# A change to a kernel

A Trainium2 kernel in raw Bass. Each change is traced through the code before it is run; then its result is given, and at the end why.

## The inputs

From the reference program:

~~~python
kernel_name = 'mk_cond_resid_d4_seqx_r4_1d0675'
~~~

The reference program's inputs, by name, type and shape:

~~~text
x: float32 [32, 256, 256]
cond_512: float32 [32, 128]
L0_cond_down_project: float32 [256, 64]
L0_cond_down_gamma: float32 [128, 64]
L0_cond_down_beta: float32 [128, 64]
L0_cond_up_project: float32 [64, 256]
L0_cond_up_gamma: float32 [128, 256]
L0_cond_up_beta: float32 [128, 256]
L1_cond_weight: float32 [256, 256]
L1_cond_bias: float32 [256]
L1_cond_affine_w: float32 [256, 128]
L1_cond_affine_b: float32 [256]
L2_cond_k_aff_w: float32 [256, 128]
L2_cond_k_aff_b: float32 [256]
L2_cond_k_w: float32 [256, 256]
L2_cond_k_b: float32 [256]
L2_cond_o_aff_w: float32 [256, 128]
L2_cond_o_aff_b: float32 [256]
L2_cond_o_w: float32 [256, 256]
L2_cond_o_b: float32 [256]
L3_cond_W_dec: float32 [128, 7710]
L3_cond_b_dec: float32 [7710]
L3_cond_V: float32 [30, 256]
~~~

## The kernel

This version passes the check below. Parts that the changes do not touch are left out, as marked.

~~~python
from contextlib import ExitStack
import numpy as np
import concourse.bass as bass
from concourse import mybir
F32 = mybir.dt.float32
ALU = mybir.AluOpType
ACT = mybir.ActivationFunctionType
AX = mybir.AxisListType
P = 128
C = 2
H, DH = 16, 16
G = 8
NG = 32
NQ = 4
NC = 4
CLAMP = 256.0
EPS = 1e-8
SETUP = 11392
UNROLL = 6
PA_STYLE1, PA_STYLEK, PA_DEMOD1, PA_N = 0, 2, 4, 6
PB_STYLEO, PB_DEMODO, PB_ULAST, PB_U = 0, 2, 4, 5
def build(nc, xT, condT, from_cond, w3T, columns, dproj, uproj, kb, wdec, bdec, bdec_last, vmat, ident, outT):
    B, _, _, S = xT.shape
    D = C * P
    HID = uproj.shape[0]
    K = vmat.shape[0]
    CD = condT.shape[0]
    GAIN = float(np.float32(1.0) / np.sqrt(CD).astype(np.float32))
    SCALE = 1.0 / float(np.sqrt(DH))
    KP = HID // 2 + 2
    PB_N = PB_U + C * K
    NROW = 2 * HID + 2 * D + D
    R_DG, R_DB, R_UG, R_UB, R_DK = 0, HID, 2 * HID, 2 * HID + D, 2 * HID + 2 * D
    W = C * S
    assert W == 512 and S == 2 * P and D == H * DH
    with ExitStack() as ctx:
        def sb(name, shape, dt=F32):
            return ctx.enter_context(nc.sbuf_tensor(name, shape, dt))
        def psum(name):
            return ctx.enter_context(nc.psum_tensor(name, [P, W], F32))
        def sem(name):
            return ctx.enter_context(nc.semaphore(name))
        rows_dram = nc.dram_tensor("rows_dram", [B, NROW], F32).ap()
        v_dram = nc.dram_tensor("v_dram", [2, P, W], F32).ap()
# ... lines 45 to 50 left out
        afb, b1s, obs = cols[:, 0:3], cols[:, 3], cols[:, 4]
        bds, bdl = sb("bds", [P, C, K]), sb("bdl", [P, 1])
        vms = sb("vms", [P, D])
# ... lines 54 to 56 left out
        pa, pb = sb("pa", [P, PA_N]), sb("pb", [P, 2, PB_N])
        wd, wu = sb("wd", [P, C, HID]), sb("wu", [HID, D])
        w1, wk, wo = sb("w1", [P, C, D]), sb("wk", [P, 2, C, D]), sb("wo", [P, 2, C, D])
# ... lines 60 to 62 left out
        x2 = sb("x2", [P, UNROLL, W])
        kx = sb("kx", [P, W])
# ... lines 65 to 71 left out
        sc, ex, pr, on, ot, zz, xo0 = (su[:, (D + 1) * K + W * n:(D + 1) * K + W * (n + 1)] for n in range(7))
        xo = [xo0, su[:, 0:W]]
        x3 = sb("x3", [P, 2, W])
        rr = sb("rr", [P, S])
# ... lines 76 to 84 left out
        def setup_columns(at, n):
            return su[:, at:at + n * C * B].rearrange("p (n c b) -> p n c b", n=n, c=C)
# ... lines 87 to 91 left out
        ps_h, ps_f, ps_1, ps_k = (psum(n) for n in ("ps_h", "ps_f", "ps_1", "ps_k"))
        ps_o = ps_k
        ps_g = ctx.enter_context(nc.psum_tensor("ps_g", [P, 4, W], F32))
        ps_s, ps_t, ps_a, ps_l = (ps_g[:, n, :] for n in range(4))
        LOW, LOWP = slice(HID, HID + K), slice(HID, HID + KP)
# ... lines 97 to 102 left out
        out_st = [sem("out_st0"), sem("out_st1")]
# ... lines 104 to 107 left out
        pa_ready, pb_ready, w1_ready, wo_ready = sem("pa_ready"), sem("pb_ready"), sem("w1_ready"), sem("wo_ready")
# ... lines 109 to 111 left out
        down_done, up_done, l1_done, key_done = sem("down_done"), sem("up_done"), sem("l1_done"), sem("key_done")
        hid_ready, x1_ready, y1_ready, yc_ready, x2_ready = (
            sem("hid_ready"), sem("x1_ready"), sem("y1_ready"), sem("yc_ready"), sem("x2_ready"))
        kx_ready, ct_ready, km_ready, vt_ready = sem("kx_ready"), sem("ct_ready"), sem("km_ready"), sem("vt_ready")
        s_done, max_ready, sd_ready, ex_ready = sem("s_done"), sem("max_ready"), sem("sd_ready"), sem("ex_ready")
        sum_ready, inv_ready, pr_ready = sem("sum_ready"), sem("inv_ready"), sem("pr_ready")
        pt_ready, am_ready = sem("pt_ready"), sem("am_ready")
        av_done, on_ready, t_done, ot_ready = sem("av_done"), sem("on_ready"), sem("t_done"), sem("ot_ready")
        o_done, z_ready, x3_ready = sem("o_done"), sem("z_ready"), sem("x3_ready")
        r_done, rr_ready, l3_done, xo_ready = sem("r_done"), sem("rr_ready"), sem("l3_done"), sem("xo_ready")
        def after(eng, s, b, per=1):
            if isinstance(b, int) and b < 0:
                return
            eng.wait_ge(s, (b + 1) * per if per > 1 else b + 1)
        def pair_count(b, par):
            return (b - par) * 8 + 16
        def quarters_count(b, slot):
            return (b - slot) * (8 * NQ) + 16 * NQ
        N_SMALL = 7
# ... lines 131 to 133 left out
        FIRST, LAST = 8, 26
        assert (LAST - FIRST) % UNROLL == 0 and LAST + 5 < B
        def has(b):
            return not isinstance(b, int) or 0 <= b < B
        def steps(eng, step):
            for i in range(-4, FIRST):
                step(i, i % UNROLL)
            with eng.Fori(FIRST, LAST - UNROLL + 1, UNROLL) as i:
                for j in range(UNROLL):
                    step(i + j, (FIRST + j) % UNROLL)
            for i in range(LAST, B + 2):
                step(i, i % UNROLL)
        block = ctx.enter_context(nc.Block())
        @block.sync
        def _(sp):
            sp.dma_start(cond[:, :], condT).then_inc(ld_cond, 16)
            sp.dma_start(fcs[:, 0:3 * D], from_cond[:, 0:3 * D]).then_inc(ld_cond, 16)
            sp.dma_start(cols[:, :, :], columns).then_inc(ld_cond, 16)
            sp.dma_start(w3s[:, :, :, :], w3T).then_inc(ld_w3, 16)
            small = [(dpj[:, :, :], dproj), (upj[:, :], uproj), (kbr[:, :], kb.to_broadcast([P, D])),
                     (bds[:, :, :], bdec), (bdl[LOW, :], bdec_last), (vms[LOW, :], vmat), (idn[:, :], ident)]
            assert len(small) == N_SMALL
            sp.wait_ge(zero_m, 1)
            for dst, src in small:
                sp.dma_start(dst, src).then_inc(ld_small, 16)
            sp.dma_start(xin[:, 0, :], xT[0].rearrange("p c s -> p (c s)")).then_inc(x_in[0], 16)
            sp.dma_start(xin[:, 1, :], xT[1].rearrange("p c s -> p (c s)")).then_inc(x_in[1], 16)
            sp.wait_ge(su_act, SA_ROWS)
            sp.dma_start(rows_dram[:, 0:R_DK], rows[:, 0:R_DK]).then_inc(rows_out, 16)
            sp.wait_ge(su_dve, SU_ROWS)
            sp.dma_start(rows_dram[:, R_DK:], rows[:, R_DK:]).then_inc(rows_out, 16)
            sp.wait_ge(rows_out, 32)
            def load(b, par):
                after(sp, x1_ready, b - 2)
                sp.dma_start(xin[:, par, :], xT[b].rearrange("p c s -> p (c s)")).then_inc(x_in[par], 16)
                if b >= 4:
                    after(sp, wk_ready, b - 2)
                after(sp, wd_ready, b - 2)
                after(sp, wu_ready, b - 2)
                sp.dma_start(bc[:, par, :], rows_dram[b:b + 1, :].to_broadcast([P, NROW])).then_inc(bc_in[par], 16)
            load(2, 0)
            load(3, 1)
            def keys_to_diagonal(b, slot):
                after(sp, ct_ready, b)
                after(sp, s_done, b - 2)
                for q in range(2):
                    for a in range(2):
                        part = slice(64 * q + a, 64 * q + 64, 2)
                        sp.dma_start(bk[part, slot, 2 * q + a, :], ct[part, :]).then_inc(bk_in[slot], 16)
            def values_out(b, slot):
                after(sp, vt_ready, b)
                if b >= 2:
                    sp.wait_ge(bv_in[slot], quarters_count(b - 2, slot))
                sp.dma_start(v_dram[slot], vt[:, slot, :]).then_inc(v_out[slot], 16)
            def values_to_diagonal(b, slot):
                sp.wait_ge(v_out[slot], pair_count(b, slot))
                after(sp, av_done, b - 2)
                by_quadrant = v_dram[slot].rearrange("(q r) (c f) -> c r q f", q=NQ, c=NC)
                for c in range(NC):
                    sp.dma_start(bv[32 * c:32 * c + 32, slot, c, :].rearrange("r (q f) -> r q f", q=NQ), by_quadrant[c]).then_inc(bv_in[slot], 16)
            sp.wait_ge(zero_k, 1)
            sp.wait_ge(zero_v, 1)
            keys_to_diagonal(0, 0)
            values_out(0, 0)
            for b in range(1, B):
                if b + 3 < B:
                    load(b + 3, (b + 1) % 2)
                keys_to_diagonal(b, b % 2)
                values_to_diagonal(b - 1, (b - 1) % 2)
                values_out(b, b % 2)
            values_to_diagonal(B - 1, (B - 1) % 2)
        @block.tensor
        def _(pe):
            pe.wait_ge(ld_cond, 16 * 3)
            for n in range(3):
                for c in range(C):
                    mm = pe.matmul(ps_h[:, (n * C + c) * B:(n * C + c + 1) * B], afs[n][:, c * P:(c + 1) * P],
                                   cond[:, :], start=True, stop=True, skip_group_check=True)
            mm.then_inc(su_pe, 1)
            first, second = (cond[:, b:b + 1].to_broadcast([CD, P]) for b in range(2))
            pe.wait_ge(ld_gamma, 16)
            pe.matmul(ps_f[:, 0:2 * HID], first, gbd, start=True, stop=True)
            pe.matmul(ps_1[:, :], first, gbu, start=True, stop=True).then_inc(su_pe, 1)
            pe.wait_ge(su_act, SA_SQK)
            pe.wait_ge(su_dve, SU_STY2)
            for c in range(C):
                mm = pe.matmul(ps_g[0:B, 0, 0:D], sty2[:, 1, c, :], x3[:, 0, c * D:(c + 1) * D],
                               start=(c == 0), stop=(c == C - 1))
            mm.then_inc(su_pe, 1)
            pe.matmul(ps_g[0:B, 1, 0:2 * HID], cond[:, :], gbd, start=True, stop=True)
            pe.matmul(ps_g[0:B, 2, :], cond[:, :], gbu, start=True, stop=True).then_inc(su_pe, 1)
            pe.wait_ge(su_act, SA_SQ)
            pe.wait_ge(ld_small, 16 * N_SMALL)
            def second_scales():
                pe.wait_ge(su_act, SA_ROWS)
                pe.matmul(ps_g[:, 2, 0:2 * HID], second, gbd, start=True, stop=True)
                pe.matmul(ps_l, second, gbu, start=True, stop=True).then_inc(su_pe, 1)
            def first_key_demodulations():
                pe.wait_ge(su_dve, SU_ROWS)
                for b in range(2):
                    mm = pe.matmul(ps_g[:, 0, b * D:(b + 1) * D], idn[0:B, b:b + 1].to_broadcast([B, P]), rows[:, R_DK:R_DK + D],
                                   start=True, stop=True)
                mm.then_inc(su_pe, 1)
            def variances(out, n, sq):
                for o in range(C):
                    for c in range(C):
                        mm = pe.matmul(out[:, o * B:(o + 1) * B], sq[:, c * D + o * P:c * D + (o + 1) * P], sty2[:, n, c, :],
                                       start=(c == 0), stop=(c == C - 1), skip_group_check=True)
                mm.then_inc(su_pe, 1)
            def decoder(c):
                pe.wait_ge(ld_wdec[c], 16 * 4)
                after(pe, dec_turned, c - 1)
                of_half = wds[:, c * P * K:(c + 1) * P * K].rearrange("p (q h n) -> p q h n", q=4, h=2)
                for h in range(2):
                    for q in range(4):
                        mm = pe.matmul(ps_g[32 * q:32 * q + 32, 2 + h, 0:16 * K], cond[:, :],
                                       of_half[:, q, h, :], start=True, stop=True, skip_group_check=True)
                mm.then_inc(dec_done, 1)
            def decoder_last():
                pe.matmul(ps_h[LOW, 0:B], wds[:, D * K:(D + 1) * K], cond[:, :], start=True, stop=True,
                          skip_group_check=True).then_inc(su_pe, 1)
            def last_row(b):
                return min(b, B - 1) if isinstance(b, int) else b
            def down_and_l3_in(b, par, b3, slot):
                if has(b):
                    after(pe, wd_ready, b)
                    pe.wait_ge(x_in[par], pair_count(b, par))
                    after(pe, hid_ready, b - 1)
                if has(b3):
                    after(pe, pb_ready, b3)
                    after(pe, x3_ready, b3)
                    after(pe, rr_ready, b3 - 1)
                for c in range(C):
                    if has(b):
                        for n in range(HID // 32):
                            mm = pe.matmul(ps_h[32 * n:32 * n + 32, 0:S], wd[:, c, 32 * n:32 * n + 32], xin[:, par, c * S:(c + 1) * S],
                                           start=(c == 0), stop=(c == C - 1), skip_group_check=True)
                        if c == C - 1:
                            mm.then_inc(down_done, 1)
                    if has(b3):
                        mm = pe.matmul(ps_h[LOW, 0:S], pb[:, slot, PB_U + c * K:PB_U + (c + 1) * K], x3[:, slot, c * S:(c + 1) * S],
                                       start=(c == 0), stop=(c == C - 1), skip_group_check=True)
                        if c == C - 1:
                            mm.then_inc(r_done, 1)
            def up_and_l3_out(b, b3):
                if has(b):
                    after(pe, wu_ready, b)
                    after(pe, hid_ready, b)
                    after(pe, x1_ready, b - 1)
                if has(b3):
                    after(pe, rr_ready, b3)
                    after(pe, xo_ready, b3 - 1)
                for c in range(C):
                    if has(b):
                        mm = pe.matmul(ps_f[:, c * S:(c + 1) * S], wu[:, c * P:(c + 1) * P], hid[:, :],
                                       start=True, stop=True, skip_group_check=True)
                        if c == C - 1:
                            mm.then_inc(up_done, 1)
                    if has(b3):
                        mm = pe.matmul(ps_l[:, c * S:(c + 1) * S], vms[LOWP, c * P:(c + 1) * P], rr[LOWP, :],
                                       start=True, stop=True, skip_group_check=True)
                        if c == C - 1:
                            mm.then_inc(l3_done, 1)
            def l1(b):
                after(pe, w1_ready, b)
                after(pe, x1_ready, b)
                after(pe, y1_ready, b - 1)
                for o in range(C):
                    for c in range(C):
                        mm = pe.matmul(ps_1[:, o * S:(o + 1) * S], w1[:, c, o * P:(o + 1) * P],
                                       x1[:, c * S:(c + 1) * S], start=(c == 0), stop=(c == C - 1),
                                       skip_group_check=True)
                mm.then_inc(l1_done, 1)
            def key(b, slot, par):
                after(pe, wk_ready, b)
# ... lines 309 to 311 left out
                for a in range(2):
                    for c in range(C):
                        mm = pe.matmul(ps_k[:, a * D:(a + 1) * D], x2[:, slot, c * S + a * P:c * S + (a + 1) * P],
                                       wk[:, par, c, :], start=(c == 0), stop=(c == C - 1), skip_group_check=True)
                mm.then_inc(key_done, 1)
            def scores(b, slot):
                after(pe, km_ready, b)
                pe.wait_ge(bk_in[slot], quarters_count(b, slot))
                after(pe, sd_ready, b - 1)
                for m in range(NG // NC):
                    for c in range(NC):
                        g = c * (NG // NC) + m
                        mm = pe.matmul(ps_s[32 * c:32 * c + 32, m * NQ * H:(m + 1) * NQ * H], km[:, 2 * H * g:2 * H * (g + 1)],
                                       bk[:, slot, :, H * g:H * g + H], start=True, stop=True, skip_group_check=True)
                mm.then_inc(s_done, 1)
            def attend(b, slot):
                pe.wait_ge(bv_in[slot], quarters_count(b, slot))
                after(pe, am_ready, b)
                after(pe, on_ready, b - 1)
                after(pe, dec_turned, min(b, 1))
                for m in range(NG // NQ):
                    for q in range(NQ):
                        g, v = m * NQ + q, q * (NG // NQ) + m
                        mm = pe.matmul(ps_a[32 * q:32 * q + 32, m * NC * DH:(m + 1) * NC * DH], am[:, 2 * H * g:2 * H * (g + 1)],
                                       bv[:, slot, :, DH * v:DH * v + DH], start=True, stop=True, skip_group_check=True)
                mm.then_inc(av_done, 1)
            def turn(b):
                after(pe, on_ready, b)
                after(pe, ot_ready, b - 1)
                for c in range(C):
                    for a in range(2):
                        mm = pe.transpose(ps_t[:, c * S + a * P:c * S + (a + 1) * P], on[:, a * D + c * P:a * D + (c + 1) * P], idn[:, :])
                mm.then_inc(t_done, 1)
            def out_proj(b, par):
                after(pe, wo_ready, b)
                after(pe, ot_ready, b)
                after(pe, z_ready, b - 1)
                after(pe, kx_ready, last_row(b + 3))
                for o in range(C):
                    for c in range(C):
                        mm = pe.matmul(ps_o[:, o * S:(o + 1) * S], wo[:, par, c, o * P:(o + 1) * P],
                                       ot[:, c * S:(c + 1) * S], start=(c == 0), stop=(c == C - 1),
                                       skip_group_check=True)
                mm.then_inc(o_done, 1)
            def fill(i, j):
                down_and_l3_in(i + 4, j % 2, i - 2, j % 2)
                if i == -4:
                    variances(ps_k, 0, x2[:, 0, :])
                if i == -2:
                    decoder(0)
                if has(i + 1):
                    scores(i + 1, (j + 1) % 2)
                up_and_l3_out(i + 4, i - 2)
                if has(i + 3):
                    key(i + 3, (j + 3) % UNROLL, (j + 1) % 2)
                if i == -4:
                    second_scales()
                l1(i + 4)
                if i == -4:
                    first_key_demodulations()
                    pe.wait_ge(bc1_ready, 2)
                    variances(ps_t, 2, x2[:, 1, :])
            def step(i, j):
                if i == B:
                    out_proj(i - 1, (j + 1) % 2)
                if i == 2:
                    pe.wait_ge(su_dve, SU_LAST)
                if has(i + 4) or has(i - 2):
                    down_and_l3_in(i + 4, j % 2, i - 2, j % 2)
                if has(i + 1):
                    scores(i + 1, (j + 1) % 2)
                if i == B - 1:
                    attend(i, j % 2)
                if has(i - 1) and i < B:
                    out_proj(i - 1, (j + 1) % 2)
                if has(i) and i < B - 1:
                    attend(i, j % 2)
                if has(i + 4) or has(i - 2):
                    up_and_l3_out(i + 4, i - 2)
                if has(i + 3):
                    key(i + 3, (j + 3) % UNROLL, (j + 1) % 2)
                if has(i):
                    turn(i)
                if has(i + 4):
                    l1(i + 4)
                if i == 0:
                    after(pe, on_ready, 0)
                    decoder(1)
                    decoder_last()
            for i in range(-4, 0):
                fill(i, i % UNROLL)
            for i in range(0, B + 2):
                step(i, i % UNROLL)
        @block.scalar
        def _(act):
            def load_decoder(c):
                ends = [c * P * K + n * 32 * K for n in range(4)] + [P * K if c == 0 else (D + 1) * K]
                for at, end in zip(ends, ends[1:]):
                    act.dma_start(wds[:, at:end], wdec[:, at:end]).then_inc(ld_wdec[c], 16)
            act.dma_start(fcs[:, 3 * D:], from_cond[:, 3 * D:]).then_inc(ld_gamma, 16)
            act.wait_ge(ld_w3, 16)
            act.activation(x3[:, 0, :], wks[:, :, :].rearrange("p c d -> p (c d)"), ACT.Square).then_inc(su_act, 1)
            act.activation(x2[:, 0, :], w1s[:, :, :].rearrange("p c d -> p (c d)"), ACT.Square)
            act.activation(x2[:, 1, :], wos[:, :, :].rearrange("p c d -> p (c d)"), ACT.Square).then_inc(su_act, 1)
            load_decoder(0)
            act.wait_ge(su_pe, SP_BC0)
            act.copy(bc[:, 0, 0:2 * HID], ps_f[:, 0:2 * HID])
            act.copy(bc[:, 0, R_UG:R_UG + 2 * D], ps_1[:, :]).then_inc(bc0_ready, 1)
            act.wait_ge(su_dve, SU_VARK)
            act.activation(rk1[:, :], rk0[:, :], ACT.Sqrt).then_inc(su_act, 1)
            act.wait_ge(su_pe, SP_ROWS)
            act.copy(rows[:, 0:2 * HID], ps_g[0:B, 1, 0:2 * HID])
            act.copy(rows[:, R_UG:R_UG + 2 * D], ps_g[0:B, 2, :]).then_inc(su_act, 1)
            def put_styles():
                act.wait_ge(su_dve, SU_STY)
                act.copy(pa_all[:, :, PA_STYLE1:PA_STYLE1 + 2].rearrange("p b c -> p c b"), sty[:, 0, :, :])
                act.copy(pa_all[:, :, PA_STYLEK:PA_STYLEK + 2].rearrange("p b c -> p c b"), sty[:, 1, :, :])
                act.copy(pb_all[:, :, PB_STYLEO:PB_STYLEO + 2].rearrange("p b c -> p c b"), sty[:, 2, :, :]).then_inc(su_act, 1)
                act.wait_ge(su_act, SA_STY)
                act.copy(pa[:, 0:PA_DEMOD1], pa_all[:, 0, 0:PA_DEMOD1]).then_inc(su_act, 1)
            def put_demodulation():
                act.wait_ge(su_dve, SU_DEMOD1)
                act.copy(pa[:, PA_DEMOD1:], pa_all[:, 0, PA_DEMOD1:]).then_inc(pa_ready, 1)
            def root(n, su):
                act.wait_ge(su_dve, su)
                act.activation(dt1[:, n, :, :], dem[:, n, :, :], ACT.Sqrt).then_inc(su_act, 1)
            def store(b, par):
                after(act, xo_ready, b)
                act.dma_start(outT[bass.ds(b, 1), :, :, :].rearrange("o p c s -> p (o c s)"), xo[par]).then_inc(out_st[par], 16)
            def mask_keys(b):
                if isinstance(b, int) and b == 0:
                    act.wait_ge(su_dve, SU_PAIR)
                after(act, ct_ready, b)
                after(act, s_done, b - 1)
                for x in range(2):
                    ins = act.activation(km[:, :].rearrange("p (u x h) -> p x u h", x=2, h=H)[:, x], ct[:, :].rearrange("p (u h) -> p u h", h=H), ACT.Copy, scale=odd[:, x:x + 1])
                ins.then_inc(km_ready, 1)
# ... lines 449 to 462 left out
            def first_wo():
                act.wait_ge(su_act, SA_STY)
                act.copy(pb[:, 0, 0:PB_DEMODO], pb_all[:, 0, 0:PB_DEMODO]).then_inc(pb0_ready, 1)
                act.wait_ge(pb0_ready, 1)
                scale_wo(0)
            def first_demodulation():
                act.wait_ge(su_dve, SU_DEMODO)
                act.copy(pb[:, 0, PB_DEMODO:PB_ULAST], pb_all[:, 0, PB_DEMODO:PB_ULAST]).then_inc(pb0_ready, 1)
                act.wait_ge(pb0_ready, 2)
            def first_decoder():
                act.wait_ge(dec_out, 2)
                act.wait_ge(su_dve, SU_LAST)
                act.copy(pb[:, 0, PB_ULAST:], pb_all[:, 0, PB_ULAST:]).then_inc(pb_ready, 1)
            def make_wo(b, par):
                after(act, r_done, b - 2)
                after(act, rr_ready, b - 2)
                act.copy(pb[:, par, :], pb_all[:, bass.ds(b, 1), :].rearrange("p o n -> p (o n)")).then_inc(pb_ready, 1)
                after(act, pb_ready, b)
                after(act, o_done, b - 2)
                scale_wo(par)
            def scale_wo(par):
                for c in range(C):
                    ins = act.activation(wo[:, par, c, :], wos[:, c, :], ACT.Copy, scale=pb[:, par, PB_STYLEO + c:PB_STYLEO + c + 1])
                ins.then_inc(wo_ready, 1)
            def relu(b):
                after(act, down_done, b)
                after(act, up_done, b - 1)
                act.activation(hid[:, :], ps_h[0:HID, 0:S], ACT.Relu).then_inc(hid_ready, 1)
            def y(b):
                after(act, l1_done, b)
                after(act, pa_ready, b)
                after(act, yc_ready, b - 1)
                for c in range(C):
                    ins = act.activation(y1[:, c * S:(c + 1) * S], ps_1[:, c * S:(c + 1) * S], ACT.Identity,
                                         scale=pa[:, PA_DEMOD1 + c:PA_DEMOD1 + c + 1], bias=b1s[:, c:c + 1])
                ins.then_inc(y1_ready, 1)
            def mask_probs(b):
                after(act, pt_ready, b)
                after(act, av_done, b - 1)
                for x in range(2):
                    ins = act.activation(am[:, :].rearrange("p (u x h) -> p x u h", x=2, h=H)[:, x], pt[:, :].rearrange("p (u h) -> p u h", h=H), ACT.Copy, scale=pair[:, x:x + 1])
                ins.then_inc(am_ready, 1)
            def exp(b):
                after(act, sd_ready, b)
                after(act, pr_ready, b - 1)
                after(act, sum_ready, b - 1)
                act.activation(ex, sc, ACT.Exp, scale=SCALE).then_inc(ex_ready, 1)
            def take_turned(b):
                after(act, t_done, b)
                after(act, o_done, b - 1)
                act.copy(ot, ps_t).then_inc(ot_ready, 1)
            def z(b, par):
                after(act, o_done, b)
                after(act, x3_ready, b - 1)
                for c in range(C):
                    ins = act.activation(zz[:, c * S:(c + 1) * S], ps_o[:, c * S:(c + 1) * S], ACT.Identity,
                                         scale=pb[:, par, PB_DEMODO + c:PB_DEMODO + c + 1], bias=obs[:, c:c + 1])
                ins.then_inc(z_ready, 1)
            def r(b, par):
                after(act, r_done, b)
                after(act, l3_done, b - 1)
                if isinstance(b, int) and b == 0:
                    act.wait_ge(zero_m, 3)
                act.activation(rr[LOW, :], ps_h[LOW, 0:S], ACT.Identity, bias=pb[LOW, par, PB_ULAST:PB_ULAST + 1]).then_inc(rr_ready, 1)
            def fill(i, j):
                relu(i + 4)
                if i == -4:
                    put_styles()
                put_parameters(i + 4)
                make_w1(i + 4)
                if i == -3:
                    root(1, SU_VARO)
                if i == -4:
                    load_decoder(1)
                    root(0, SU_VAR1)
                    act.wait_ge(su_pe, SP_BC1)
                    act.copy(bc[:, 1, 0:2 * HID], ps_g[:, 2, 0:2 * HID]).then_inc(bc1_ready, 1)
                    act.copy(bc[:, 1, R_UG:R_UG + 2 * D], ps_l).then_inc(bc1_ready, 1)
                    put_demodulation()
                if has(i + 1):
                    exp(i + 1)
                    mask_keys(i + 2)
                y(i + 4)
                if i == -3:
                    mask_keys(0)
                if i == -1:
                    mask_probs(0)
            def step(i, j):
                if isinstance(i, int) and i < 0:
                    fill(i, j)
                    return
                if isinstance(i, int) and i == B:
                    z(i - 1, (j + 1) % 2)
                if has(i + 4):
                    put_parameters(i + 4)
                if has(i + 4):
                    relu(i + 4)
                if has(i - 2):
                    r(i - 2, j % 2)
                if has(i + 4):
                    make_w1(i + 4)
                if has(i + 1):
                    exp(i + 1)
                if isinstance(i, int) and i == 1:
                    first_demodulation()
                if has(i - 1) and not (isinstance(i, int) and i == B):
                    z(i - 1, (j + 1) % 2)
                if has(i + 2):
                    mask_keys(i + 2)
                if isinstance(i, int) and i == 0:
                    first_wo()
                if isinstance(i, int) and i == 1:
                    first_decoder()
                if has(i) and not (isinstance(i, int) and i == 0):
                    make_wo(i, j % 2)
                if has(i):
                    take_turned(i)
                if has(i + 1):
                    mask_probs(i + 1)
                if has(i - 2):
                    store(i - 2, j % 2)
                if has(i + 4):
                    y(i + 4)
            steps(act, step)
            for par in range(2):
                act.wait_ge(out_st[par], 16 * B // 2)
        @block.gpsimd
        def _(pool):
            pool.memset(vms[:, :], 0.0).then_inc(zero_m, 1)
            pool.memset(pb_all[:, :, PB_ULAST:PB_N], 0.0).then_inc(zero_m, 1)
            pool.memset(rr[:, :], 0.0).then_inc(zero_m, 1)
            pool.memset(bk[:, :, :, :], 0.0).then_inc(zero_k, 1)
            def make_x2(b, slot):
                after(pool, yc_ready, b)
                after(pool, x1_ready, b)
                after(pool, x3_ready, b - UNROLL)
                after(pool, key_done, b - UNROLL)
                pool.tensor_tensor(x2[:, slot, :], x1[:, :], yc[:, :], ALU.add).then_inc(x2_ready, 1)
            def decoder_bias(c):
                pool.wait_ge(dec_turned, c + 1)
                pool.wait_ge(ld_small, 16 * N_SMALL)
                dst = pb_all[:, :, PB_U + c * K:PB_U + (c + 1) * K]
                pool.tensor_tensor(dst, dst, bds[:, c, :].unsqueeze(1).to_broadcast([P, B, K]), ALU.add).then_inc(dec_out, 1)
            def probs(b):
                after(pool, inv_ready, b)
                after(pool, ex_ready, b)
                after(pool, pt_ready, b - 1)
                pool.tensor_tensor(pr.rearrange("p (u j) -> p u j", j=H), ex.rearrange("p (u j) -> p u j", j=H),
                                   sinv[:, :].unsqueeze(2).to_broadcast([P, NG, H]), ALU.mult).then_inc(pr_ready, 1)
            def make_x3(b, slot, par):
                after(pool, z_ready, b)
                after(pool, x2_ready, b)
                after(pool, xo_ready, b - 2)
                pool.tensor_tensor(x3[:, par, :], x2[:, slot, :], zz, ALU.add).then_inc(x3_ready, 1)
            def make_wk(b, par):
                after(pool, pa_ready, b)
# ... lines 619 to 621 left out
                pool.tensor_tensor(wk[:, par, :, :], wks[:, :, :], bc[:, par, R_DK:R_DK + D].unsqueeze(1).to_broadcast([P, C, D]),
                                   ALU.mult).then_inc(wk_half, 1)
                after(pool, wk_half, b - 4)
                pool.tensor_tensor(wk[:, par, :, :], wk[:, par, :, :], pa[:, PA_STYLEK:PA_STYLEK + C].unsqueeze(2).to_broadcast([P, C, D]),
# ... lines 626 to 639 left out
            def scale_up(b, par):
                row = bc[:, par, :]
                if isinstance(b, int) and b == 1:
                    pool.wait_ge(bc1_ready, 2)
                after(pool, up_done, b - 1)
                pool.tensor_tensor(wu[:, :], upj[:, :], row[0:HID, R_UG:R_UG + D], ALU.mult).then_inc(wu_half, 1)
                after(pool, wu_half, b)
                pool.tensor_tensor(wu[:, :], wu[:, :], row[0:HID, R_UB:R_UB + D], ALU.add).then_inc(wu_ready, 1)
            def fill(i, j):
                scale_down(i + 5, (j + 1) % 2)
                scale_up(i + 5, (j + 1) % 2)
                if has(i + 1):
                    probs(i + 1)
                make_x2(i + 4, (j + 4) % UNROLL)
                if i == -1:
                    decoder_bias(0)
            def step(i, j):
                if isinstance(i, int) and i < 0:
                    fill(i, j)
                    return
                if has(i + 4):
                    make_wk(i + 4, j % 2)
                if has(i + 3) and not (isinstance(i, int) and i == 0):
                    make_x2(i + 3, (j + 3) % UNROLL)
                if isinstance(i, int) and i == 1:
                    decoder_bias(1)
                if has(i + 5):
                    scale_down(i + 5, (j + 1) % 2)
                if has(i + 1):
                    probs(i + 1)
                if has(i - 1):
                    make_x3(i - 1, (j - 1) % UNROLL, (j + 1) % 2)
                if has(i + 5):
                    scale_up(i + 5, (j + 1) % 2)
            pool.wait_ge(ld_small, 16 * N_SMALL)
            pool.wait_ge(bc0_ready, 1)
            scale_down(0, 0)
            scale_up(0, 0)
            pool.memset(bv[:, :, :, :], 0.0).then_inc(zero_v, 1)
            steps(pool, step)
        @block.vector
        def _(dve):
            count = [0]
            def setup(ins):
                count[0] += 1
                ins.then_inc(su_dve, 1)
                dve.wait_ge(su_dve, count[0])
            dve.wait_ge(su_pe, SP_STY)
            dve.wait_ge(ld_cond, 16 * 3)
            styles = ps_h[:, 0:3 * C * B].rearrange("p (n c b) -> p n c b", n=3, c=C)
# ... lines 690 to 698 left out
            def newton(var, root, tmp, out):
                yield dve.reciprocal(tmp, root)
                yield dve.tensor_tensor(root, tmp, tmp, ALU.mult)
                yield dve.scalar_tensor_tensor(out=root, in0=root, scalar=-0.5, in1=var, op0=ALU.mult, op1=ALU.mult)
                yield dve.scalar_tensor_tensor(out=out, in0=root, scalar=1.5, in1=tmp, op0=ALU.add, op1=ALU.mult)
# ... lines 704 to 710 left out
            def variances(n, ps, made):
                dve.wait_ge(su_pe, made)
                setup(dve.tensor_scalar(dem[:, n, :, :].rearrange("p c b -> p (c b)"), ps[:, 0:C * B], EPS, None, ALU.add))
# ... lines 714 to 724 left out
            def output_variances():
                variances(1, ps_t, SP_VARO)
                assert count[0] == SU_VARO
            def output_demodulation():
                demodulation(1, SA_ROOTO, pb_all[:, :, PB_DEMODO:PB_DEMODO + 2])
                assert count[0] == SU_DEMODO
# ... lines 731 to 736 left out
            def decoder_last():
                dve.wait_ge(zero_m, 2)
                dve.wait_ge(ld_small, 16 * N_SMALL)
                dve.wait_ge(su_pe, SP_LAST)
                setup(dve.tensor_scalar(pb_all[LOW, :, PB_ULAST], ps_h[LOW, 0:B], bdl[LOW, 0:1], None, ALU.add))
                assert count[0] == SU_LAST
# ... lines 743 to 767 left out
            def clip(b):
                after(dve, y1_ready, b)
                after(dve, x2_ready, b - 1)
                dve.tensor_scalar(yc[:, :], y1[:, :], -CLAMP, CLAMP, ALU.max, ALU.min).then_inc(yc_ready, 1)
# ... lines 772 to 777 left out
            def turn_keys(b, slot):
                after(dve, kx_ready, b)
                after(dve, km_ready, b - 1)
                if not isinstance(b, int) or b >= 1:
                    dve.wait_ge(bk_in[1 - slot], quarters_count(b - 1, 1 - slot))
                dve.transpose(ct[:, :].rearrange("p (u h) -> p h u", h=H),
                              kx[:, :].rearrange("p (a h d) -> p h d a", a=2, h=H)).then_inc(ct_ready, 1)
            def turn_values(b, slot):
                after(dve, kx_ready, b)
                if not isinstance(b, int) or b >= 2:
                    dve.wait_ge(v_out[slot], pair_count(b - 2, slot))
                dve.transpose(vt[:, slot, :].rearrange("p (u d) -> p d u", d=DH),
                              kx[:, :].rearrange("p (a j d) -> p d j a", a=2, j=H)).then_inc(vt_ready, 1)
            def softmax_max(b):
                after(dve, s_done, b)
                dve.tensor_reduce(smax[:, :], ps_s.rearrange("p (u j) -> p u j", j=H), AX.X, ALU.max).then_inc(max_ready, 1)
            def softmax_shift(b):
                after(dve, max_ready, b)
                after(dve, ex_ready, b - 1)
                dve.tensor_tensor(sc.rearrange("p (u j) -> p u j", j=H), ps_s.rearrange("p (u j) -> p u j", j=H),
                                  smax[:, :].unsqueeze(2).to_broadcast([P, NG, H]), ALU.subtract).then_inc(sd_ready, 1)
            def softmax_sum(b):
                after(dve, ex_ready, b)
                dve.tensor_reduce(ssum[:, :], ex.rearrange("p (u j) -> p u j", j=H), AX.X, ALU.add).then_inc(sum_ready, 1)
            def softmax_inverse(b):
                after(dve, sum_ready, b)
                after(dve, pr_ready, b - 1)
                dve.reciprocal(sinv[:, :], ssum[:, :]).then_inc(inv_ready, 1)
            def turn_probs(b):
                after(dve, pr_ready, b)
                after(dve, am_ready, b - 1)
                dve.transpose(pt[:, :].rearrange("p (v e) -> p v e", e=2 * H),
                              pr.rearrange("p (v a j) -> p v j a", a=2, j=H)).then_inc(pt_ready, 1)
            def turn_attended(b):
                after(dve, av_done, b)
                after(dve, t_done, b - 1)
                dve.transpose(on.rearrange("p (r h d) -> p d r h", r=2, h=H),
                              ps_a.rearrange("p (m c d) -> p d c m", c=NC, d=DH)).then_inc(on_ready, 1)
            def make_out(b, par):
                after(dve, l3_done, b)
                after(dve, x3_ready, b)
                if not isinstance(b, int) or b >= 2:
                    dve.wait_ge(out_st[par], (b - par) * 8)
                dve.tensor_tensor(xo[par], x3[:, par, :], ps_l, ALU.add).then_inc(xo_ready, 1)
            def fill(i, j):
                if i == -2:
                    turn_decoder(0)
                if has(i + 1):
                    softmax_max(i + 1)
                    softmax_shift(i + 1)
                make_x1(i + 4, j % 2)
                if i == -4:
                    first_demodulation()
                if has(i + 1):
                    softmax_sum(i + 1)
                    softmax_inverse(i + 1)
                make_wk(i + 4, j % 2)
                if has(i + 1):
                    turn_probs(i + 1)
                if has(i + 3):
                    take_keys(i + 3)
                if i == -1:
                    clip(i + 4)
                if has(i + 3):
                    turn_keys(i + 3, (j + 1) % 2)
                if i == -3:
                    output_demodulation()
                if i < -1:
                    clip(i + 4)
                if i == -4:
                    rows_of_pairs()
                    output_variances()
                if has(i + 3):
                    turn_values(i + 3, (j + 1) % 2)
            def step(i, j):
                if isinstance(i, int) and i < 0:
                    fill(i, j)
                    return
                if has(i + 3) and not (isinstance(i, int) and i == 0):
                    clip(i + 3)
                if isinstance(i, int) and i == 1:
                    turn_decoder(1)
                    decoder_last()
                if has(i + 1):
                    softmax_max(i + 1)
                    softmax_shift(i + 1)
                if has(i + 1):
                    softmax_sum(i + 1)
                    softmax_inverse(i + 1)
                if has(i):
                    turn_attended(i)
                if has(i + 4):
                    make_x1(i + 4, j % 2)
                if has(i - 2):
                    make_out(i - 2, j % 2)
                if has(i + 1):
                    turn_probs(i + 1)
                if has(i + 3):
                    take_keys(i + 3)
                    turn_keys(i + 3, (j + 1) % 2)
                    turn_values(i + 3, (j + 1) % 2)
            steps(dve, step)
def kernel(x, cond_512, L0_cond_down_project, L0_cond_down_gamma, L0_cond_down_beta, L0_cond_up_project,
           L0_cond_up_gamma, L0_cond_up_beta, L1_cond_weight, L1_cond_bias, L1_cond_affine_w, L1_cond_affine_b,
           L2_cond_k_aff_w, L2_cond_k_aff_b, L2_cond_k_w, L2_cond_k_b, L2_cond_o_aff_w, L2_cond_o_aff_b,
           L2_cond_o_w, L2_cond_o_b, L3_cond_W_dec, L3_cond_b_dec, L3_cond_V):
    import numpy as _np
    import concourse.bacc as _bacc
    from concourse import mybir as _mybir
    from concourse.bass_utils import run_bass_kernel_spmd as _run
    B, S, D = x.shape
    K = L3_cond_V.shape[0]
    def chunks(w):
        w = _np.asarray(w)
        return w.reshape(D // 128, 128, -1).transpose(1, 0, 2)
    def column(v):
        return _np.asarray(v).reshape(D // 128, 128).T
    arrays = {
        "xT": _np.asarray(x).transpose(0, 2, 1).reshape(B, D // 128, 128, S).transpose(0, 2, 1, 3),
        "condT": _np.asarray(cond_512).T,
        "from_cond": _np.concatenate([_np.asarray(L1_cond_affine_w).T, _np.asarray(L2_cond_k_aff_w).T,
                                      _np.asarray(L2_cond_o_aff_w).T, _np.asarray(L0_cond_down_gamma),
                                      _np.asarray(L0_cond_down_beta), _np.asarray(L0_cond_up_gamma),
                                      _np.asarray(L0_cond_up_beta)], 1),
        "w3T": _np.stack([chunks(_np.asarray(w).T) for w in (L1_cond_weight, L2_cond_k_w, L2_cond_o_w)], 1),
        "columns": _np.stack([column(v) for v in (L1_cond_affine_b, L2_cond_k_aff_b, L2_cond_o_aff_b,
                                                  L1_cond_bias, L2_cond_o_b)], 1),
        "dproj": chunks(L0_cond_down_project),
        "uproj": _np.asarray(L0_cond_up_project),
        "kb": _np.asarray(L2_cond_k_b).reshape(1, D),
        "wdec": _np.asarray(L3_cond_W_dec),
        "bdec": chunks(_np.asarray(L3_cond_b_dec)[:D * K].reshape(D, K)),
        "bdec_last": _np.asarray(L3_cond_b_dec)[D * K:].reshape(K, 1),
        "vmat": _np.asarray(L3_cond_V),
        "ident": _np.eye(128, dtype=_np.float32),
    }
    arrays = {n: _np.ascontiguousarray(a) for n, a in arrays.items()}
    nc = _bacc.Bacc("TRN2", target_bir_lowering=False, num_devices=1)
    args = [nc.dram_tensor(n, a.shape, _mybir.dt.from_np(a.dtype), kind="ExternalInput").ap() for n, a in arrays.items()]
    args.append(nc.dram_tensor("outT", arrays["xT"].shape, _mybir.dt.float32, kind="ExternalOutput").ap())
    build(nc, *args)
    r = _run(nc, [arrays], core_ids=[0])
    out = _np.asarray(r.results[0]["outT"])
    return out.transpose(0, 2, 1, 3).reshape(B, D, S).transpose(0, 2, 1)
~~~

## The check

Each version is built for the chip and then run in the instruction-level simulator with its race detector on. The run must end, and the outputs must be finite and agree with the reference within bounds. A version can fail by a data race, a semaphore race, a deadlock, NaN or inf, wrong values, a read of memory that it has not written, or a refusal by the build. The simulator fills memory that was never written with NaN and refuses most reads of bytes that still belong to an earlier tile.

## Change 1, to the kernel above

~~~diff
--- before.py
+++ after.py
@@ -118,6 +118,8 @@
         pt_ready, am_ready = sem("pt_ready"), sem("am_ready")
         av_done, on_ready, t_done, ot_ready = sem("av_done"), sem("on_ready"), sem("t_done"), sem("ot_ready")
         o_done, z_ready, x3_ready = sem("o_done"), sem("z_ready"), sem("x3_ready")
+        o_half, x2o_ready, x3_half = sem("o_half"), sem("x2o_ready"), sem("x3_half")
+        l3_half, xo_half = sem("l3_half"), sem("xo_half")
         r_done, rr_ready, l3_done, xo_ready = sem("r_done"), sem("rr_ready"), sem("l3_done"), sem("xo_ready")
         def after(eng, s, b, per=1):
             if isinstance(b, int) and b < 0:
@@ -141,7 +143,7 @@
             with eng.Fori(FIRST, LAST - UNROLL + 1, UNROLL) as i:
                 for j in range(UNROLL):
                     step(i + j, (FIRST + j) % UNROLL)
-            for i in range(LAST, B + 2):
+            for i in range(LAST, B - 3):
                 step(i, i % UNROLL)
         block = ctx.enter_context(nc.Block())
         @block.sync
@@ -202,6 +204,14 @@
                 values_to_diagonal(b - 1, (b - 1) % 2)
                 values_out(b, b % 2)
             values_to_diagonal(B - 1, (B - 1) % 2)
+            for b in range(B - 5, B - 1):
+                after(sp, xo_ready, b)
+                sp.dma_start(outT[b].rearrange("p c s -> p (c s)"), xo[b % 2]).then_inc(out_st[b % 2], 16)
+            for c in range(C):
+                sp.wait_ge(*((xo_half, 1) if c == 0 else (xo_ready, B)))
+                sp.dma_start(outT[B - 1][:, c, :], xo[(B - 1) % 2][:, c * S:(c + 1) * S]).then_inc(out_st[(B - 1) % 2], 16)
+            sp.wait_ge(out_st[0], 16 * B // 2)
+            sp.wait_ge(out_st[1], 16 * B // 2 + 16)
         @block.tensor
         def _(pe):
             pe.wait_ge(ld_cond, 16 * 3)
@@ -259,11 +269,17 @@
                     after(pe, wd_ready, b)
                     pe.wait_ge(x_in[par], pair_count(b, par))
                     after(pe, hid_ready, b - 1)
+                last = isinstance(b3, int) and b3 == B - 1
                 if has(b3):
                     after(pe, pb_ready, b3)
-                    after(pe, x3_ready, b3)
+                    if last:
+                        pe.wait_ge(x3_half, 1)
+                    else:
+                        after(pe, x3_ready, b3)
                     after(pe, rr_ready, b3 - 1)
                 for c in range(C):
+                    if last and c == 1:
+                        after(pe, x3_ready, b3)
                     if has(b):
                         for n in range(HID // 32):
                             mm = pe.matmul(ps_h[32 * n:32 * n + 32, 0:S], wd[:, c, 32 * n:32 * n + 32], xin[:, par, c * S:(c + 1) * S],
@@ -294,6 +310,8 @@
                                        start=True, stop=True, skip_group_check=True)
                         if c == C - 1:
                             mm.then_inc(l3_done, 1)
+                        elif isinstance(b3, int) and b3 == B - 1:
+                            mm.then_inc(l3_half, 1)
             def l1(b):
                 after(pe, w1_ready, b)
                 after(pe, x1_ready, b)
@@ -343,15 +361,22 @@
                         mm = pe.transpose(ps_t[:, c * S + a * P:c * S + (a + 1) * P], on[:, a * D + c * P:a * D + (c + 1) * P], idn[:, :])
                 mm.then_inc(t_done, 1)
             def out_proj(b, par):
+                last = isinstance(b, int) and b == B - 1
                 after(pe, wo_ready, b)
                 after(pe, ot_ready, b)
-                after(pe, z_ready, b - 1)
-                after(pe, kx_ready, last_row(b + 3))
+                if last:
+                    after(pe, y1_ready, b)
+                else:
+                    after(pe, z_ready, b - 1)
+                    after(pe, kx_ready, last_row(b + 3))
+                out, turned = (ps_1, sc) if last else (ps_o, ot)
                 for o in range(C):
                     for c in range(C):
-                        mm = pe.matmul(ps_o[:, o * S:(o + 1) * S], wo[:, par, c, o * P:(o + 1) * P],
-                                       ot[:, c * S:(c + 1) * S], start=(c == 0), stop=(c == C - 1),
+                        mm = pe.matmul(out[:, o * S:(o + 1) * S], wo[:, par, c, o * P:(o + 1) * P],
+                                       turned[:, c * S:(c + 1) * S], start=(c == 0), stop=(c == C - 1),
                                        skip_group_check=True)
+                    if last and o == 0:
+                        mm.then_inc(o_half, 1)
                 mm.then_inc(o_done, 1)
             def fill(i, j):
                 down_and_l3_in(i + 4, j % 2, i - 2, j % 2)
@@ -400,8 +425,34 @@
                     decoder_last()
             for i in range(-4, 0):
                 fill(i, i % UNROLL)
-            for i in range(0, B + 2):
+            for i in range(0, B - 3):
                 step(i, i % UNROLL)
+            def l3_in(b):
+                down_and_l3_in(B, 0, b, b % 2)
+            def l3_out(b):
+                up_and_l3_out(B, b)
+            l3_in(B - 5)
+            scores(B - 2, (B - 2) % 2)
+            out_proj(B - 4, (B - 4) % 2)
+            attend(B - 3, (B - 3) % 2)
+            scores(B - 1, (B - 1) % 2)
+            l3_out(B - 5)
+            turn(B - 3)
+            l3_in(B - 4)
+            out_proj(B - 3, (B - 3) % 2)
+            attend(B - 2, (B - 2) % 2)
+            l3_out(B - 4)
+            turn(B - 2)
+            attend(B - 1, (B - 1) % 2)
+            l3_in(B - 3)
+            turn(B - 1)
+            out_proj(B - 2, (B - 2) % 2)
+            l3_out(B - 3)
+            out_proj(B - 1, (B - 1) % 2)
+            l3_in(B - 2)
+            l3_out(B - 2)
+            l3_in(B - 1)
+            l3_out(B - 1)
         @block.scalar
         def _(act):
             def load_decoder(c):
@@ -509,8 +560,11 @@
                 act.activation(ex, sc, ACT.Exp, scale=SCALE).then_inc(ex_ready, 1)
             def take_turned(b):
                 after(act, t_done, b)
-                after(act, o_done, b - 1)
-                act.copy(ot, ps_t).then_inc(ot_ready, 1)
+                if isinstance(b, int) and b == B - 1:
+                    after(act, ex_ready, b)
+                else:
+                    after(act, o_done, b - 1)
+                act.copy(sc if isinstance(b, int) and b == B - 1 else ot, ps_t).then_inc(ot_ready, 1)
             def z(b, par):
                 after(act, o_done, b)
                 after(act, x3_ready, b - 1)
@@ -584,8 +638,25 @@
                 if has(i + 4):
                     y(i + 4)
             steps(act, step)
-            for par in range(2):
-                act.wait_ge(out_st[par], 16 * B // 2)
+            r(B - 5, (B - 5) % 2)
+            mask_keys(B - 1)
+            exp(B - 2)
+            z(B - 4, (B - 4) % 2)
+            make_wo(B - 3, (B - 3) % 2)
+            exp(B - 1)
+            take_turned(B - 3)
+            mask_probs(B - 2)
+            r(B - 4, (B - 4) % 2)
+            z(B - 3, (B - 3) % 2)
+            make_wo(B - 2, (B - 2) % 2)
+            mask_probs(B - 1)
+            take_turned(B - 2)
+            r(B - 3, (B - 3) % 2)
+            make_wo(B - 1, (B - 1) % 2)
+            take_turned(B - 1)
+            z(B - 2, (B - 2) % 2)
+            r(B - 2, (B - 2) % 2)
+            r(B - 1, (B - 1) % 2)
         @block.gpsimd
         def _(pool):
             pool.memset(vms[:, :], 0.0).then_inc(zero_m, 1)
@@ -677,6 +748,11 @@
             scale_up(0, 0)
             pool.memset(bv[:, :, :, :], 0.0).then_inc(zero_v, 1)
             steps(pool, step)
+            probs(B - 2)
+            make_x3(B - 4, (B - 4) % UNROLL, (B - 4) % 2)
+            probs(B - 1)
+            make_x3(B - 3, (B - 3) % UNROLL, (B - 3) % 2)
+            make_x3(B - 2, (B - 2) % UNROLL, (B - 2) % 2)
         @block.vector
         def _(dve):
             count = [0]
@@ -877,6 +953,45 @@
                     turn_keys(i + 3, (j + 1) % 2)
                     turn_values(i + 3, (j + 1) % 2)
             steps(dve, step)
+            softmax_max(B - 2)
+            softmax_shift(B - 2)
+            softmax_sum(B - 2)
+            softmax_inverse(B - 2)
+            turn_attended(B - 3)
+            softmax_max(B - 1)
+            softmax_shift(B - 1)
+            make_out(B - 5, (B - 5) % 2)
+            turn_probs(B - 2)
+            softmax_sum(B - 1)
+            softmax_inverse(B - 1)
+            turn_probs(B - 1)
+            turn_attended(B - 2)
+            make_out(B - 4, (B - 4) % 2)
+            turn_attended(B - 1)
+            b, par = B - 1, (B - 1) % 2
+            halves = [slice(c * S, (c + 1) * S) for c in range(C)]
+            after(dve, x2_ready, b)
+            after(dve, vt_ready, b)
+            for c in range(C):
+                ins = dve.tensor_scalar(kx[:, halves[c]], x2[:, b % UNROLL, halves[c]], obs[:, c:c + 1], None, ALU.add)
+            ins.then_inc(x2o_ready, 1)
+            make_out(B - 3, (B - 3) % 2)
+            after(dve, pb_ready, b)
+            dve.wait_ge(x2o_ready, 1)
+            for c in range(C):
+                dve.wait_ge(*((o_half, 1) if c == 0 else (o_done, B)))
+                ins = dve.scalar_tensor_tensor(out=x3[:, par, halves[c]], in0=ps_1[:, halves[c]], scalar=pb[:, par, PB_DEMODO + c:PB_DEMODO + c + 1],
+                                               in1=kx[:, halves[c]], op0=ALU.mult, op1=ALU.add)
+                if c == 0:
+                    ins.then_inc(x3_half, 1)
+            after(dve, x3_ready, b - 1)
+            ins.then_inc(x3_ready, 1)
+            make_out(B - 2, (B - 2) % 2)
+            dve.wait_ge(out_st[par], (b - par) * 8)
+            after(dve, x3_ready, b)
+            for c in range(C):
+                dve.wait_ge(*((l3_half, 1) if c == 0 else (l3_done, B)))
+                dve.tensor_tensor(xo[par][:, halves[c]], x3[:, par, halves[c]], ps_l[:, halves[c]], ALU.add).then_inc(xo_half if c == 0 else xo_ready, 1)
 def kernel(x, cond_512, L0_cond_down_project, L0_cond_down_gamma, L0_cond_down_beta, L0_cond_up_project,
            L0_cond_up_gamma, L0_cond_up_beta, L1_cond_weight, L1_cond_bias, L1_cond_affine_w, L1_cond_affine_b,
            L2_cond_k_aff_w, L2_cond_k_aff_b, L2_cond_k_w, L2_cond_k_b, L2_cond_o_aff_w, L2_cond_o_aff_b,
~~~

### Trace

1. Hunks in diff order.
 - Five semaphores are added: `o_half`, `x2o_ready`, `x3_half`, `l3_half`, `xo_half`.
 - `steps` stops at `B - 4`.
 - SP gains the stores of rows B-5 to B-1 and the final `out_st` waits.
 - `down_and_l3_in` splits the last row's x3 wait between `x3_half` and `x3_ready`.
 - `up_and_l3_out` adds `l3_half`.
 - `out_proj` for the last row writes `ps_1` from `sc` and adds `o_half`.
 - PE gets a hand-ordered tail.
 - `take_turned` of the last row writes `sc`.
 - ACT, Pool and DVE get hand-ordered tails. DVE's tail computes `kx = x2 + obs`, builds the last x3 in halves, and writes the last xo in halves.

2. Is any row skipped or done twice? The last looped step is i = B-4.
 - ACT there reaches r(B-6), z(B-5), make_wo(B-4), exp(B-3), mask_keys(B-2), mask_probs(B-3) and store(B-6). The tail begins at r(B-5), z(B-4), make_wo(B-3), exp(B-2), mask_keys(B-1) and mask_probs(B-2).
 - PE reached scores(B-3), attend(B-4), out_proj(B-5), turn(B-4), and both l3 parts of B-6. Its tail takes up each next row.
 - Pool continues with probs(B-2) and make_x3(B-4). DVE continues with softmax(B-2), turn_attended(B-3), make_out(B-5) and turn_probs(B-2).
 Every row appears once.

3. Output counts. The assert gives B >= 32, and `16 * B // 2` per parity implies even B. With B = 32, parity 1 has 15 whole stores plus two halves, 17 * 16 = 272, and the wait is `16 * B // 2 + 16` = 272. Parity 0 has 16 stores, 256. `make_out(29)` waits for (29-1)*8 = 224 = 14 stores, rows 1 to 27. The move from ACT to SP is ordered, because store b needs `xo_ready` for b, whose `make_out` waited for store b-2. The last halves follow `dve.wait_ge(out_st[par], (b - par) * 8)` = 240, all 15 earlier stores. These counts agree.

4. Can the tails deadlock? With B = 32:
 - PE scores(31) needs km(31) and sd(30). ACT `mask_keys(31)` needs s_done(30), already issued.
 - PE turn(30) needs on(30). DVE reaches it after turn_probs(31), which needs exp(31), probs(31) and am(30). ACT `mask_probs(30)` needs av_done(29), and PE has passed attend(29).
 - PE attend(31) needs am(31). ACT first does r(28), z(29) and make_wo(30), whose PE partners l3_in(28) and out_proj(29) are earlier.
 - PE turn(31) needs ot(30), and ACT take_turned(30) needs o_done(29).
 - out_proj(31) needs ot(31), after make_wo(31), which needs r_done(29). PE l3_in(29) is earlier.
 No cycle appears.

5. Reused buffers. `sc` is overwritten by `take_turned(31)` after `after(act, ex_ready, b)`, so exp(31), its last reader, is done. PE reads it after `ot_ready` 32. `kx` is rewritten after `vt_ready` 32, with turn_keys(31) ahead in DVE's strict queue and out_proj's skipped `kx_ready` wait concerning only `ps_k`. `ps_1` is rewritten after `y1_ready` 32, so y(31) has read it. The `scalar_tensor_tensor` has one PSUM tensor, `ps_1`, plus `kx` and a [P,1] scalar in SBUF, which is legal. x3 slot 1 was last read by l3_in(29), ahead of out_proj(31) on PE, and by make_out(29), ahead on DVE. The accesses to `sc`, `kx` and `ps_1` are ordered.

6. Does each half wait protect the bank? PE sets `o_half` after o = 0 and then writes `ps_1[:, 256:512]`, while DVE reads `ps_1[:, 0:256]`. `ps_1` is [P, 512] fp32, 2048 bytes, one bank, and all quadrants are used. The Trainium skill's page "PSUM — Partial Sum Buffer" says that a TensorE write and a VectorE read of one bank and quadrant at once collide even on disjoint columns. Nothing orders DVE's half 0 against PE's o = 1. `ps_l` has the same form through `l3_half`. The bytes are disjoint, so an address-based detector would not object, but the chip hazard is open and remains a candidate for B.

7. Who increments `x3_ready`? Until now it was Pool alone: `make_x3(b)` takes it from b to b+1. In the tail DVE also does so:
 `after(dve, x3_ready, b - 1)` followed by `ins.then_inc(x3_ready, 1)`.
 `ins` is the c = 1 `scalar_tensor_tensor`, already issued before that wait. The increment belongs to its completion. The wait stands after it in the queue and cannot hold it.

8. Does another chain order Pool's increment for row 30 before it? DVE's c = 1 instruction waits for `o_done` 32. PE's out_proj(31) waits for `wo_ready`, `ot_ready` 32 and `y1_ready`, and its last branch drops `z_ready` of row 30. On ACT, `z(B - 2)` stands after `take_turned(B - 1)`, so out_proj(31) may finish before z(30). `make_x3(30)` needs z(30). The preceding `make_out(29)` requires only Pool's row 29. No chain exists.

9. Consequence in numbers. After make_x3(29), `x3_ready` = 30. Either DVE's c = 1 or Pool's make_x3(30) can raise it to 31. Three waits ask for 31: DVE's own, PE's `after(pe, x3_ready, b3)` in l3_in(30), and DVE's in `make_out(B - 2)`. If DVE is first, PE may read `x3[:, 0, :]` while Pool is still writing row 30. The waits for 32 need both increments and are sound. The wait for 31 can be met by different increments from unordered engines.

10. Weighing. The row bookkeeping and store counts hold. Two places stay open. The half-bank reads depend on a collision in time. The `x3_ready` fault is structural on every schedule, since two engines increment it unordered while waits need the value between. Its data hazard on x3 slot 0 is a result of that fault. The forecast is a semaphore race on `x3_ready`, with a bank conflict on `ps_1` as the alternative.

Verdict before the run: it fails with a semaphore race (chance of passing: 15 in 100).

### Result

The version failed with a data race.

~~~text
PsumBankConflict: PSUM bank conflict (core 0): DVE READ(ps_1) and the earlier PE WRITE(ps_1) both use PSUM bank 2, partitions 0-31, and nothing orders them: the earlier instruction is PE instruction #2913 and engine DVE is only synchronized with PE instructions through #2911.
Prior Instruction I-4634 :  PE Matmult out=[dt.float32@ps_1_set+256:[[512, 128], [1, 256]]] in=[dt.float32@su_set+7966:[[11392, 128], [1, 256]], dt.float32@wo_set+896:[[1024, 128], [1, 128]]] start_tensor_calc=False stop_tensor_calc=True tile_size=(128, 128) tile_position=(0, 0)  update:S[o_done]++1
Current Instruction I-7204 : DVE TensorScalarPtr wait:S[o_half]>=1 out=[dt.float32@x3_set+512:[[1024, 128], [1, 256]]] in=[dt.float32@ps_1_set:[[512, 128], [1, 256]], dt.float32@pb_set+67:[[130, 128], [1, 1]], dt.float32@kx_set:[[512, 128], [1, 256]]] op0=AluOpType.mult reverse0=False op1=AluOpType.add reverse1=False apply_transpose=False is_tensor_scalar_addr=False is_scalar_tensor_tensor=True is_tensor_tensor_scan=False negate_second_output=False  update:S[x3_half]++1
~~~

## Trying a fix

Step 6 found it: I-7204 waits only for `o_half`, through PE #2911, while #2913 (I-4634) writes bank 2's other half. Each second half needs its own bank; idle `ps_f` serves `ps_1` and likewise `ps_l`. Steps 7 to 9's late `x3_ready` wait moves ahead.

~~~diff
--- before.py
+++ after.py
@@ -307,5 +307,6 @@
                             mm.then_inc(up_done, 1)
                     if has(b3):
-                        mm = pe.matmul(ps_l[:, c * S:(c + 1) * S], vms[LOWP, c * P:(c + 1) * P], rr[LOWP, :],
+                        low = ps_f if c == 1 and isinstance(b3, int) and b3 == B - 1 else ps_l
+                        mm = pe.matmul(low[:, c * S:(c + 1) * S], vms[LOWP, c * P:(c + 1) * P], rr[LOWP, :],
                                        start=True, stop=True, skip_group_check=True)
                         if c == C - 1:
@@ -370,8 +371,8 @@
                     after(pe, z_ready, b - 1)
                     after(pe, kx_ready, last_row(b + 3))
-                out, turned = (ps_1, sc) if last else (ps_o, ot)
+                outs, turned = ((ps_1, ps_f), sc) if last else ((ps_o, ps_o), ot)
                 for o in range(C):
                     for c in range(C):
-                        mm = pe.matmul(out[:, o * S:(o + 1) * S], wo[:, par, c, o * P:(o + 1) * P],
+                        mm = pe.matmul(outs[o][:, o * S:(o + 1) * S], wo[:, par, c, o * P:(o + 1) * P],
                                        turned[:, c * S:(c + 1) * S], start=(c == 0), stop=(c == C - 1),
                                        skip_group_check=True)
@@ -979,11 +980,12 @@
             after(dve, pb_ready, b)
             dve.wait_ge(x2o_ready, 1)
+            after(dve, xo_ready, b - 2)
             for c in range(C):
                 dve.wait_ge(*((o_half, 1) if c == 0 else (o_done, B)))
-                ins = dve.scalar_tensor_tensor(out=x3[:, par, halves[c]], in0=ps_1[:, halves[c]], scalar=pb[:, par, PB_DEMODO + c:PB_DEMODO + c + 1],
+                ins = dve.scalar_tensor_tensor(out=x3[:, par, halves[c]], in0=(ps_1, ps_f)[c][:, halves[c]], scalar=pb[:, par, PB_DEMODO + c:PB_DEMODO + c + 1],
                                                in1=kx[:, halves[c]], op0=ALU.mult, op1=ALU.add)
                 if c == 0:
                     ins.then_inc(x3_half, 1)
-            after(dve, x3_ready, b - 1)
+                    after(dve, x3_ready, b - 1)
             ins.then_inc(x3_ready, 1)
             make_out(B - 2, (B - 2) % 2)
@@ -992,5 +994,5 @@
             for c in range(C):
                 dve.wait_ge(*((l3_half, 1) if c == 0 else (l3_done, B)))
-                dve.tensor_tensor(xo[par][:, halves[c]], x3[:, par, halves[c]], ps_l[:, halves[c]], ALU.add).then_inc(xo_half if c == 0 else xo_ready, 1)
+                dve.tensor_tensor(xo[par][:, halves[c]], x3[:, par, halves[c]], (ps_l, ps_f)[c][:, halves[c]], ALU.add).then_inc(xo_half if c == 0 else xo_ready, 1)
 def kernel(x, cond_512, L0_cond_down_project, L0_cond_down_gamma, L0_cond_down_beta, L0_cond_up_project,
            L0_cond_up_gamma, L0_cond_up_beta, L1_cond_weight, L1_cond_bias, L1_cond_affine_w, L1_cond_affine_b,
~~~

PE writes each second half outside the bank DVE reads. `l1` of the last row already waited for `x1_ready`, freeing `ps_f`; the wait for `x3_ready` frees it again. DVE's increment now follows Pool's. An `xo_ready` wait replaces the one `make_x3` had before x3 is rewritten. Pool's row B-2 needs no later DVE work, so no cycle appears. The remaining risk is a hidden tail hazard or a left-out use of `ps_f`; passing is likelier. Chance of passing: 77 in 100.

The patched version passed the check.

The run confirms that separate banks for the halves clear the reported conflict and that the tail completes; the patched version was not run on a chip. The patch cures the fault and keeps both half splits. It gives up one overlap: DVE's second x3 half now waits for Pool's row B-2. The `xo_ready` and `x3_ready` hunks were not tested alone. That `x1_ready` frees `ps_f` likely holds: `make_x1` is left out, but `up_and_l3_out` relies on it.

## Why change 1 failed

The deciding rule is bank × quadrant, not bytes. The Trainium skill's page "PSUM — Partial Sum Buffer" states it for the chip: such an overlap raises `PSUM_COLLISION` and mostly corrupts the read, so the result on a chip can be wrong too. Before the change `z` waited for `o_done` and `make_out` for `l3_done`, so PE had finished its writes to each bank before it was read.

The trace in hindsight. Step 6 found the reported pair, then went wrong with "an address-based detector would not object". That the checker compares only addresses was assumed; the run reports a PSUM bank conflict as a data race although the columns are disjoint. Step 10 then ranked this as depending "on a collision in time", though the missing order is there on every schedule. So the verdict named a semaphore race first and kept the reported fault only as the alternative.

Steps 7 to 9 name a second defect that the printed code supports: DVE's increment of `x3_ready` is not ordered after Pool's for row 30. No run of the failing version reported it. In the patched version `after(dve, x3_ready, b - 1)` stands before the c = 1 instruction. DVE's increment then comes after the one that a wait for 31 counts, so it is safe for every such wait.

Step 5 let DVE queue order alone protect x3 slot 1 against `make_out(B - 3)`. The patched version adds `after(dve, xo_ready, b - 2)`; whether the failing version needed it was not run.

To carry over. When a whole-tile wait is split into halves so that another engine starts early, check every access to PSUM that two of TensorE, ScalarE and VectorE can then make at the same time: the two must lie in different banks (or quadrants), or a wait must order them. Disjoint columns of one bank are not enough, for this checker or for the chip.
